# A change to a kernel

A Trainium2 kernel in raw Bass. Each change is traced through the code before it is run; then its result is given, and at the end why.

## The inputs

From the reference program:

~~~python
kernel_name = 'mk_flamingo_gated_d2_seqx_r8_9b3e4b'
~~~

The reference program's inputs, by name, type and shape:

~~~text
x: float32 [16, 128, 256]
ctx_2048: float32 [16, 128, 256]
mask_BxS2_if1: int32 [16, 128]
g_xattn: float32 [2]
g_ffn: float32 [2]
L0_xattn_ln_w: float32 [256]
L0_xattn_ln_b: float32 [256]
L0_xattn_wq: float32 [2048, 256]
L0_xattn_wq_scale: float32 []
L0_xattn_q_in_scale: float32 [256]
L0_xattn_wqx: float32 [2048, 256]
L0_xattn_wqx_scale: float32 []
L0_xattn_qx_in_scale: float32 [256]
L0_xattn_wk: float32 [1024, 256]
L0_xattn_wk_scale: float32 []
L0_xattn_k_in_scale: float32 [256]
L0_xattn_wv: float32 [1024, 256]
L0_xattn_wv_scale: float32 []
L0_xattn_v_in_scale: float32 [256]
L0_xattn_w_kv_x: float32 [2048, 256]
L0_xattn_qln_w: float32 [128]
L0_xattn_qln_b: float32 [128]
L0_xattn_kln_w: float32 [128]
L0_xattn_kln_b: float32 [128]
L0_xattn_qxln_w: float32 [128]
L0_xattn_qxln_b: float32 [128]
L0_xattn_kxln_w: float32 [128]
L0_xattn_kxln_b: float32 [128]
L0_xattn_wproj: float32 [256, 4096]
L0_xattn_proj_w_scale: float32 []
L0_xattn_proj_in_scale: float32 []
L0_xattn_proj_smooth: float32 [4096]
L0_ffn_gate_w: float32 [704, 256]
L0_ffn_up_w: float32 [704, 256]
L0_ffn_down_w: float32 [256, 704]
L0_ffn_gate_s: float32 [704]
L0_ffn_up_s: float32 [704]
L0_ffn_down_s: float32 [256]
L1_xattn_w_q: float32 [256, 256]
L1_xattn_w_k: float32 [64, 256]
L1_xattn_w_v: float32 [64, 256]
L1_xattn_w_o: float32 [256, 256]
L1_xattn_b_o: float32 [256]
L1_ffn_w_gate: float32 [256, 8]
L1_ffn_w1: float32 [8, 256, 1024]
L1_ffn_w2: float32 [8, 1024, 256]
~~~

## The kernel

This version passes the check below. Parts that the changes do not touch are left out, as marked.

~~~python
from contextlib import ExitStack
import numpy as np
import concourse.bass as bass
from concourse import mybir
F32 = mybir.dt.float32
FR = mybir.dt.float32r
BF16 = mybir.dt.bfloat16
I32 = mybir.dt.int32
U32 = mybir.dt.uint32
U16 = mybir.dt.uint16
ALU = mybir.AluOpType
ACT = mybir.ActivationFunctionType
AX = mybir.AxisListType.X
NB = 16
S = 128
# ... lines 16 to 19 left out
N = G * NB
TWO20 = float(2 ** 20)
QMIN = 1.5 * 2.0 ** 14
QMAX = 448.0 * TWO20
# ... lines 24 to 37 left out
    at, n = {}, 0
    for name in SMALL:
        at[name] = n
# ... lines 41 to 45 left out
    def up(self):
        self.n += 1
        return self.sem, 1
    def at(self):
        return self.sem, self.n
def build(nc, x, xctxT, maskT, maskrow, small, wqT, wqxT, wkT, wvT, wkvT, smooth, wprojT, gateT, upT, downT, downs,
# ... lines 52 to 54 left out
    with ctx:
# ... lines 56 to 60 left out
            def sb(name, shape, dt=F32):
                return stack.enter_context(nc.sbuf_tensor(name, shape, dt))
# ... lines 63 to 65 left out
        PA = psum("PA", [128, 1024])
# ... lines 67 to 69 left out
        PO = psum("PO", [128, 2, 512])
        PC = psum("PC", [128, 512])
        PT = PC[:, 256:512].bitcast(BF16)
        POa, POb = PO[:, 0, :], PO[:, 1, :]
        PAh = [PA[:, 0:512], PA[:, 512:1024]]
        sb = sbt(ctx)
# ... lines 76 to 96 left out
        s_act, s_dve, s_pool = sem("act"), sem("dve"), sem("pool")
        acs, vs, ps = Steps(s_act), Steps(s_dve), Steps(s_pool)
# ... lines 99 to 133 left out
        def root_guess(v, bs, signal=None):
            r = slice(bs[0], bs[-1] + 1)
            v.tensor_scalar(rt[:, 0, r], mv[:, r, 1], EPS, None, ALU.add).then_inc(*vs.up())
            v.wait_ge(*vs.at())
            guess(v, rt[:, 0, r], rt[:, 1, r], signal)
        def root_rounds(e, own, bs, last=None):
            r = slice(bs[0], bs[-1] + 1)
            newton(e, own, rt[:, 0, r], rt[:, 1, r], rt[:, 2, r], last)
        def root_shift(v, bs, signal):
            r = slice(bs[0], bs[-1] + 1)
            root_guess(v, bs)
            root_rounds(v, vs, bs)
            v.scalar_tensor_tensor(out=rt[:, 2, r], in0=mv[:, r, 0], scalar=-1.0, in1=rt[:, 1, r],
                                   op0=ALU.mult, op1=ALU.mult).then_inc(signal, 1)
        def scaled(v, src, dst, bs, signal=None):
            for b in bs:
                i = v.tensor_scalar(dst(b), src(b), mv[:, b, 0:1], rt[:, 1, b:b + 1], ALU.subtract, ALU.mult)
            if signal is not None:
                i.then_inc(signal, 1)
            else:
                i.then_inc(*vs.up())
        def scaled_act(a, src, dst, bs, signal):
            for b in bs:
                i = a.activation(dst(b), src(b), ACT.Identity, bias=rt[:, 2, b:b + 1], scale=rt[:, 1, b:b + 1])
            i.then_inc(signal, 1)
        s_x = [sem(f"x{i}") for i in range(4)]
        s_small, s_ident, s_identb, s_th, s_cx = (sem(n) for n in ("small", "ident", "identb", "th", "cx"))
        s_lguess, s_lroot = sem("lguess"), sem("lroot")
        s_lnorm = sem("lnorm")
        att0 = ExitStack()
        sb = sbt(att0)
        XB = sb("XB", [128, 2, 2, NT], BF16)
        CH = sb("CH", [128, 2, NT], FR)
        CL = sb("CL", [128, 2, NT], FR)
        CR = sb("CR", [128, 512])
        QM = [sb(f"QM{i}", [128, 512], BF16) for i in range(2)]
        scq = sb("scq", [128, 4, 2])
        csc = sb("csc", [128, 4, 2])
        WH0 = sb("WH0", [128, 2, 768], FR)
        WL0 = sb("WL0", [128, 2, 768], FR)
        early = ExitStack()
        sb = sbt(early)
        LNT = sb("LNT", [128, 2, 512])
        QS = [sb(f"QS{i}", [128, 512]) for i in range(2)]
        early.close()
        sb = sbt(att0)
        PH1 = sb("PH1", [128, 4, H], FR)
        PLo1 = sb("PLo1", [128, 4, H], FR)
# ... lines 182 to 188 stand in the diff
        WH = [WH0, sb("WH1", [128, 2, 768], FR)]
        WL = [WL0, sb("WL1", [128, 2, 768], FR)]
# ... lines 191 to 204 stand in the diff
        RB = [sb(f"RB{i}", [128, 512], BF16) for i in range(2)]
        RT = sb("RT", [128, 512], FR)
        mx = [sb(f"mx{i}", [128, 4], BF16) for i in range(2)]
        vv = [sb(f"vv{i}", [128, 12]) for i in range(2)]
        yy = [sb(f"yy{i}", [128, 12]) for i in range(2)]
        half = sb("half", [128, 12])
        kinds = ("s_q", "s_qx", "s_k", "s_v")
        scales = ("wqs", "wqxs", "wks", "wvs")
        xc = xctxT.rearrange("(c p) t -> p c t", p=128)
        qa, qb = range(4), range(4, NB)
        s_zact, s_zm, s_zshift, s_zv, s_za = (sem(n) for n in ("zact", "zm", "zshift", "zv", "za"))
        s_qturn, s_lnt, s_qy, s_qm, s_qs, s_q = (sem(n) for n in ("qturn", "lnt", "qy", "qm", "qs", "q"))
        s_c, s_ch, s_ctx = (sem(n) for n in ("c", "ch", "ctx"))
        s_sc, s_sr, s_srv = (sem(n) for n in ("sc", "sr", "srv"))
        s_rsm = [sem("rsm0"), sem("rsm1")]
        s_w, s_w1, s_wsc, s_wmean, s_wcen, s_wh, s_wl, s_w3, s_ph, s_pl = (
            sem(n) for n in ("w", "w1", "wsc", "wmean", "wcen", "wh", "wl", "w3", "ph", "pl"))
        s_proja, s_proj, s_sqa, s_sqb, s_vev, s_red, s_rstd, s_mul, s_Tq, s_T, s_evk = (
            sem(n) for n in ("proja", "proj", "sqa", "sqb", "vev", "red", "rstd", "mul", "Tq", "T", "evk"))
        s_S, s_mx, s_ST, s_ex, s_LO, s_y0, s_ys, s_rb, s_T2, s_rt, s_C, s_add = (
            sem(n) for n in ("S", "mx", "ST", "ex", "LO", "y0", "ys", "rb", "T2", "rt", "C", "add"))
        s_vq, s_tz, s_xf = sem("vq"), sem("tz"), sem("xf")
        def ready_w(g, c):
            if g == 0:
                return (s_w1 if c else s_w), 16 * 6
            return s_w, 16 * (8 + 14 * (g - 1) + 6 * (c + 1))
        def ready_p(g):
            return s_w, 16 * (8 + 14 * g)
        def raws(g):
            return WR[:], PPP[:] if g == 0 else WR[:]
        def high(ap):
            return ap.bitcast(BF16).rearrange("p (n two) -> p n two", two=2)[:, :, 1]
        W_LOAD0, W_SCALE0, W_CENTRE0, W_SPLIT0, W_THIRDS0 = 2, 3, 5, 7, 8
        W_SCALE1, W_CENTRE1, W_SPLIT1, W_THIRDS1, W_PROJ = 9, 11, 13, 14, 17
        def weight_steps(n):
            out_ = []
            for g_ in range(1, G):
                at_ = n - NB * (g_ - 1)
                if at_ in (W_LOAD0, W_SCALE0, W_CENTRE0, W_SPLIT0, W_THIRDS0, W_SCALE1, W_CENTRE1, W_SPLIT1, W_THIRDS1,
                           W_PROJ):
                    out_.append((at_, g_))
            return sorted(out_, reverse=True)
        def quad_at(n):
            return (n // 4 + 1, 2 * (n % 4)) if n < 12 else None
        def sp_weights(sp, g, c):
            offs = [256 * g, 256 * g, 1024 + 128 * g, 128 * g, 128 * g, 128 * g]
            srcs = [(wqT, 0, 256), (wqxT, 256, 256), (wkvT, 512, 128), (wkvT, 640, 128), (wkT, 768, 128), (wvT, 896, 128)]
            if g and c == 0:
                sp.wait_ge(s_pl, g)
            if g and c:
                sp.wait_ge(s_w3, 2 * g + 1)
                sp.wait_ge(s_wl, 2 * g + 1)
            for (w, c0, m), o in zip(srcs, offs):
                sp.dma_start(raws(g)[c][:, c0:c0 + m], w[128 * c:128 * c + 128, o:o + m]).then_inc(
                    s_w1 if g == 0 and c else s_w, 16)
        def sp_proj_weights(sp, g):
            sp.wait_ge(s_w3, 2 * g + 2)
            sp.wait_ge(s_wl, 2 * g + 2)
            for part in range(2):
                r0 = 2048 * part + 256 * g
                sp.dma_start(WR[:, 512 * part:512 * part + 512].rearrange("p (c n) -> p c n", c=2),
                             wprojT[r0:r0 + 256, :].rearrange("(c p) n -> p c n", p=128)).then_inc(s_w, 16)
        def sp_smooth(sp, g):
            if g == 0:
                sp.wait_ge(s_sr, 32)
            if g > 1:
# ... lines 271 to 278 stand in the diff
                sp.wait_ge(s_ctx, i)
            sp.dma_start(CR[:], xc[:, c, 512 * q4:512 * q4 + 512]).then_inc(s_c, 16)
        def sp_attention_0(sp):
            xv = x.rearrange("b p h -> p b h")
            for i in range(4):
                sp.dma_start(X[:, 4 * i:4 * i + 4, :], xv[:, 4 * i:4 * i + 4, :]).then_inc(s_x[i], 16)
            sp_weights(sp, 0, 0)
            sp_weights(sp, 0, 1)
# ... lines 287 to 303 stand in the diff
                    sp_context(sp, 2 * (n // 4 + 1) + n % 4)
        def pe_quad_turn(pe, q4):
            if q4 == 1:
                pe.wait_ge(s_za, 1)
            else:
                pe.wait_ge(s_zv, 1 if q4 == 0 else q4)
            if q4 == 0:
                pe.wait_ge(s_ident, 1)
            if q4 in (1, 2):
                pe.wait_ge(s_lnt, 2 * q4)
            if q4 == 3:
                pe.wait_ge(s_evk, 4)
            for c, bank in ((0, B1), (1, B2)):
                for j in range(4):
                    i = pe.transpose(bank[:, 128 * j:128 * j + 128], z_of(4 * q4 + j)[:, 128 * c:128 * c + 128], identf[:])
                i.then_inc(s_qturn, 1)
        def pe_proj(pe, i):
            g, b = divmod(i, NB)
            wh, wl, wb = WH[g % 2], WL[g % 2], W3[g % 2]
            bs = slice(S * b, S * b + S)
            q4 = b // 4
            if b == 0:
                pe.wait_ge(s_wl, 2 * g + 2)
            if g == 0 and b % 4 == 0:
                pe.wait_ge(s_q, 8 * q4 + 4)
            if i:
                pe.wait_ge(s_sqa, i)
            for k in range(2):
                for c in range(2):
                    pe.matmul(PA[:, 256 * k:256 * k + 256], XQ[:, k, c, bs], wh[:, c, 256 * k:256 * k + 256],
                              start=c == 0, stop=False)
                    t = pe.matmul(PA[:, 256 * k:256 * k + 256], XQ[:, k, c, bs], wl[:, c, 256 * k:256 * k + 256],
                                  start=False, stop=c == 1)
            t.then_inc(s_proja, 1)
            if i:
                pe.wait_ge(s_vev, i)
            if g == 0 and b % 4 == 0:
                pe.wait_ge(s_ctx, 2 * q4 + 2)
            for c in range(2):
                pe.matmul(PA[:, 512:768], CH[:, c, bs], wh[:, c, 512:768], start=c == 0, stop=False)
                pe.matmul(PA[:, 512:768], CH[:, c, bs], wl[:, c, 512:768], start=False, stop=False)
                pe.matmul(PA[:, 512:768], CL[:, c, bs], wh[:, c, 512:768], start=False, stop=c == 1)
            if b == 0:
                pe.wait_ge(s_w3, 2 * g + 2)
            if g == 0 and b % 4 == 0:
                pe.wait_ge(s_q, 8 * q4 + 8)
            for k in range(2):
                for c in range(2):
                    for part in range(3):
                        t = pe.matmul(PA[:, 768 + 128 * k:896 + 128 * k], XB[:, k, c, bs], wb[:, c, part, 128 * k:128 * k + 128],
                                      start=c == 0 and part == 0, stop=c == 1 and part == 2)
            t.then_inc(s_proj, 1)
        def pe_trans(pe, i, turned):
            pe.wait_ge(s_mul, i + 1)
            if turned:
                pe.wait_ge(s_lnt, turned)
            for h in range(6):
                dst = B1[:, 128 * h:128 * h + 128] if h < 4 else B2[:, 128 * (5 - h):128 * (5 - h) + 128]
                t = pe.transpose(dst, QN[i % 4][:, 128 * h:128 * h + 128], identf[:])
                if h == 3:
                    t.then_inc(s_Tq, 1)
            t.then_inc(s_T, 1)
        def pe_scores(pe, i):
            q, k = high(QT[i % 2][:]), high(KT[i % 2][:])
            if i:
                pe.wait_ge(s_ex, i)
            else:
                pe.wait_ge(s_evk, 1)
            for h in range(4):
                t = pe.matmul(SS[:, 128 * h:128 * h + 128], q[:, 128 * h:128 * h + 128],
                              k[:, 128 * (h // 2):128 * (h // 2) + 128], start=True, stop=True)
            t.then_inc(s_S, 1)
        def pe_shifted(pe, i):
            q, k, m = QT[i % 2], KT[i % 2], mx[i % 2]
            pe.wait_ge(s_mx, i + 1)
            for z in range(2):
                pe.matmul(SS[:, 256 * z:256 * z + 256], k[:, 128 * z:128 * z + 128], q[:, 256 * z:256 * z + 256],
                          start=True, stop=False)
                for h in (2 * z, 2 * z + 1):
                    t = pe.matmul(SS[:, 128 * h:128 * h + 128], m[:, h:h + 1].broadcast_to([128, 128]), negib[:],
# ... lines 384 to 390 stand in the diff
            if i:
# ... lines 392 to 398 stand in the diff
            if i:
                pe.wait_ge(s_add, i)
            for h in range(4):
                t = pe.transpose(PT[:, 128 * h:128 * h + 128], RB[i % 2][:, 128 * h:128 * h + 128], identb[:])
            t.then_inc(s_T2, 1)
        def pe_outproj(pe, i):
            g = i // NB
            pe.wait_ge(s_rt, i + 1)
            if i % NB == 0:
                pe.wait_ge(s_pl, g + 1)
            for n, w in enumerate((PH[g % 2], PLo[g % 2])):
                for h in range(4):
                    t = pe.matmul(PC[:, 0:256], RT[:, 128 * h:128 * h + 128], w[:, h, :], start=n == 0 and h == 0,
                                  stop=n == 1 and h == 3)
            t.then_inc(s_C, 1)
        def pe_turn_z(pe, q4):
            pe.wait_ge(s_lnorm, q4 + 1)
            if q4 == 0:
                pe.wait_ge(s_evk, N)
            else:
                pe.wait_ge(s_xf, 2 * q4)
            for c, bank in ((0, B1), (1, B2)):
                for j in range(4):
                    t = pe.transpose(bank[:, 128 * j:128 * j + 128], z_of(4 * q4 + j)[:, 128 * c:128 * c + 128], identf[:])
                t.then_inc(s_tz, 1)
        def pe_attention_0(pe):
            pe_quad_turn(pe, 0)
            pe.wait_ge(s_identb, 2)
            pe_quad_turn(pe, 1)
            for n in range(N + 9):
                if 0 <= n - 6 < N:
                    pe_weigh(pe, n - 6)
                if 0 <= n - 4 < N:
                    pe_trans(pe, n - 4, {4: 6, 8: 8}.get(n))
                if 0 <= n - 5 < N:
                    pe_shifted(pe, n - 5)
                if 0 <= n - 7 < N:
                    pe_turn(pe, n - 7)
                if n < N:
                    pe_proj(pe, n)
                if 0 <= n - 4 < N:
                    pe_scores(pe, n - 4)
                if 0 <= n - 7 < N:
                    pe_outproj(pe, n - 7)
                if n in (3, 7):
                    pe_quad_turn(pe, 2 if n == 3 else 3)
                if N + 5 <= n < N + 8:
                    pe_turn_z(pe, n - N - 5)
# ... lines 447 to 461 left out
            a.activation(QY[i % 3][:], LNT[:, c], ACT.Copy, scale=sc).then_inc(s_qy, 1)
            if i >= 2:
                a.wait_ge(s_q, i - 1)
            a.activation(QM[i % 2][:], LNT[:, c], ACT.Abs, scale=sc).then_inc(s_qm, 1)
        def act_context(a, i):
            q4, c = divmod(i, 2)
            a.wait_ge(s_c, 16 * (i + 1))
            a.activation(CH[:, c, 512 * q4:512 * q4 + 512], CR[:], ACT.Copy).then_inc(s_ch, 1)
        def act_weights_scale(a, c):
            raw = raws(0)[c]
            a.wait_ge(*ready_w(0, c))
            for s0, s1, k in ((0, 256, 0), (256, 512, 1), (768, 896, 2), (896, 1024, 3)):
                t = a.activation(raw[:, s0:s1], raw[:, s0:s1], ACT.Copy, scale=csc[:, k, c:c + 1])
            t.then_inc(s_wsc, 1)
        def act_weights_upper(a, g, c):
            a.wait_ge(s_wcen, 2 * g + c + 1)
            if g > 1 and c == 0:
                a.wait_ge(s_proj, 16 * (g - 2) + 16)
            a.activation(WH[g % 2][:, c], raws(g)[c][:, 0:768], ACT.Copy).then_inc(s_wh, 1)
        def act_weights_proj(a, g):
            a.wait_ge(*ready_p(g))
            if g == 1:
                a.wait_ge(s_q, 32)
            if g > 1:
                a.wait_ge(s_C, 16 * (g - 2) + 16)
            a.activation(PH[g % 2][:].rearrange("p c n -> p (c n)"), WR[:], ACT.Copy).then_inc(s_ph, 1)
        def act_evac(a, i):
            a.wait_ge(s_Tq, i + 1)
            for n, o in (("q", 0), ("qx", 256)):
                a.activation(QT[i % 2][:, o:o + 256], B1[:, o:o + 256], ACT.Identity, bias=col(n + "b"), scale=col(n + "w"))
            a.wait_ge(s_T, i + 1)
            for n, o in (("k", 0), ("kx", 128)):
                t = a.activation(KT[i % 2][:, o:o + 128], B2[:, o:o + 128], ACT.Identity, bias=col(n + "b"), scale=col(n + "w"))
            t.then_inc(s_evk, 1)
        def act_expo(a, i):
            a.wait_ge(s_ST, i + 1)
            a.activation(PP[i % 2], SS[:], ACT.Exp, scale=SC0).then_inc(s_ex, 1)
        def act_turned(a, i):
            a.wait_ge(s_T2, i + 1)
            a.activation(RT[:], PT, ACT.Copy).then_inc(s_rt, 1)
        def act_copy_square(a, i):
            q = QN[i % 4]
            a.wait_ge(s_proja, i + 1)
            a.activation(q[:, 0:512], PA[:, 0:512], ACT.Copy)
            if i:
                a.wait_ge(s_red, i)
            a.activation(SQ[:, 0:512], PA[:, 0:512], ACT.Square).then_inc(s_sqa, 1)
# ... lines 509 to 515 stand in the diff
                a.wait_ge(s_tz, 2 * q4 + c + 1)
                a.activation(XF[:, c, 512 * q4:512 * q4 + 512], bank[:], ACT.Copy).then_inc(s_xf, 1)
        def act_attention_0(a):
# ... lines 519 to 525 stand in the diff
            a.wait_ge(s_sc, 1)
            act_weights_scale(a, 0)
            act_weights_scale(a, 1)
            act_quad_turned(a, 0)
            act_quad_scale(a, 0, 0)
            act_weights_upper(a, 0, 0)
            act_quad_scale(a, 0, 1)
            act_weights_upper(a, 0, 1)
            act_context(a, 1)
            for k in range(8):
                if k < 6:
                    act_quad_scale(a, 0, k + 2)
                if k == 4:
                    a.wait_ge(s_zshift, 1)
                    scaled_act(a, z_of, z_of, range(4, 8), s_za)
            act_weights_proj(a, 0)
            act_quad_turned(a, 1)
            for n in range(N + 9):
                if quad_at(n):
                    q4, k = quad_at(n)
                    act_quad_scale(a, q4, k)
                    act_quad_scale(a, q4, k + 1)
                if 0 <= n - 4 < N:
                    act_evac(a, n - 4)
                if 0 <= n - 5 < N:
                    act_expo(a, n - 5)
                if 0 <= n - 7 < N:
                    act_turned(a, n - 7)
                if n < N:
                    act_copy_square(a, n)
                for at_, g in weight_steps(n):
                    if at_ == W_SPLIT0 or at_ == W_SPLIT1:
                        act_weights_upper(a, g, at_ == W_SPLIT1)
                    if at_ == W_PROJ:
                        act_weights_proj(a, g)
                if n < 12 and 1 <= n % 4 <= 2:
                    act_context(a, 2 * (n // 4 + 1) + n % 4 - 1)
                if n in (3, 7):
                    act_quad_turned(a, 2 if n == 3 else 3)
                if N + 5 <= n < N + 8:
                    act_turn_z(a, n - N - 5)
        def dve_quad_round(v, q4, n):
            i = 8 * q4 + n
            y, m, s_ = QY[i % 3], QM[i % 2], QS[i % 2]
            v.wait_ge(s_qy, i + 1)
            v.tensor_scalar(y[:], y[:], QMAX, -QMAX, ALU.min, ALU.max).then_inc(*vs.up())
            v.wait_ge(s_qm, i + 1)
            v.tensor_scalar(m[:], m[:], QMIN, QMAX, ALU.max, ALU.min).then_inc(*vs.up())
# ... lines 574 to 576 left out
            v.scalar_tensor_tensor(out=s_[:], in0=y[:], scalar=1.0 / TWO20, in1=m[:], op0=ALU.mult, op1=ALU.add).then_inc(s_qs, 1)
# ... lines 578 to 587 left out
        def dve_weights_centre(v, g, c):
            i = 2 * g + c
            v.wait_ge(s_wsc, i + 1)
            if i:
                v.wait_ge(s_wcen, i)
            for h, n in ((0, 4), (5, 2)):
                w_ = raws(g)[c][:, 128 * h:128 * h + 128 * n].rearrange("p (h d) -> p h d", d=128)
                m = wm[:, min(h, 4):min(h, 4) + n]
                v.tensor_reduce(m, w_, AX, ALU.add).then_inc(*vs.up())
                v.wait_ge(*vs.at())
                v.tensor_scalar(m, m, 1.0 / 128, None, ALU.mult).then_inc(s_wmean, 1)
        def dve_weights_lower(v, c):
            v.wait_ge(s_wh, c + 1)
            v.tensor_tensor(WL[0][:, c], raws(0)[c][:, 0:768], WH[0][:, c], ALU.subtract).then_inc(s_wl, 1)
        def dve_maximum(v, i):
            v.wait_ge(s_S, i + 1)
            v.tensor_reduce(mx[i % 2][:], SS[:].rearrange("p (h d) -> p h d", d=128), AX, ALU.max).then_inc(s_mx, 1)
        def dve_add(v, i):
            b = i % NB
            v.wait_ge(s_C, i + 1)
            v.scalar_tensor_tensor(out=X[:, b, :], in0=PC[:, 0:256], scalar=cx[:, 0:1], in1=X[:, b, :], op0=ALU.mult,
                                   op1=ALU.add).then_inc(s_add, 1)
        def dve_reduce(v, i):
            j, h = divmod(i, 2)
            w_ = vv[j % 2]
            v.wait_ge(s_sqb, i + 1)
            v.tensor_reduce(w_[:, 6 * h:6 * h + 6], SQ[:].rearrange("p (h d) -> p h d", d=128), AX, ALU.add).then_inc(s_red, 1)
        def dve_mul(v, i):
            j, h = divmod(i, 2)
            y, q = yy[j % 2], QN[i % 4][:].rearrange("p (h d) -> p h d", d=128)
            if h == 0:
                v.wait_ge(s_rstd, j + 1)
            v.tensor_tensor(q, q, y[:, 6 * h:6 * h + 6].unsqueeze(2).broadcast_to([128, 6, 128]), ALU.mult).then_inc(s_mul, 1)
        def dve_quant(v, i):
            o = PO[:, :, 0:258].rearrange("p z (j d) -> p z j d", d=129)
            v.wait_ge(s_LO, i + 1)
            v.reciprocal(RL[:].rearrange("p (z j) -> p z j", z=2), o[:, :, :, 128]).then_inc(*vs.up())
            v.wait_ge(*vs.at())
            v.tensor_tensor(Y[:].rearrange("p (z j d) -> p z j d", z=2, j=2), o[:, :, :, 0:128],
                            RL[:].rearrange("p (z j) -> p z j", z=2).unsqueeze(3).broadcast_to([128, 2, 2, 128]),
                            ALU.mult).then_inc(s_y0, 1)
            v.wait_ge(s_y0, i + 1)
            v.tensor_scalar(Y[:], Y[:], QMAX, -QMAX, ALU.min, ALU.max).then_inc(*vs.up())
            v.wait_ge(*vs.at())
            if i:
                v.wait_ge(s_rb, i)
            v.tensor_scalar(M[:].bitcast(U16), Y[:].bitcast(U16), 0x7FFF, None, ALU.bitwise_and).then_inc(*vs.up())
            v.wait_ge(*vs.at())
            v.tensor_scalar(M[:], M[:], QMIN, None, ALU.max).then_inc(*vs.up())
            v.wait_ge(*vs.at())
            v.scalar_tensor_tensor(out=YS[:], in0=Y[:], scalar=1.0 / TWO20, in1=M[:], op0=ALU.mult, op1=ALU.add).then_inc(s_ys, 1)
        def dve_attention_0(v):
            v.wait_ge(s_ident, 1)
            v.tensor_copy(identb[:], identf[:]).then_inc(s_identb, 1)
            v.tensor_scalar(negib[:], identf[:], -1.0, None, ALU.mult).then_inc(s_identb, 1)
            v.wait_ge(s_small, 16)
            v.tensor_tensor(cx[:], col("pws"), col("pis"), ALU.mult).then_inc(*vs.up())
            v.wait_ge(*vs.at())
            v.wait_ge(s_th, 1)
            v.tensor_tensor(cx[:], cx[:], th[:, 0:1], ALU.mult).then_inc(s_cx, 1)
            for k in range(4):
                v.reciprocal(scq[:, k, :], sm[:, AT[kinds[k]]:AT[kinds[k]] + 2]).then_inc(*vs.up())
            v.wait_ge(*vs.at())
            for k in range(4):
# ... lines 652 to 657 stand in the diff
            root_shift(v, range(NB), s_zm)
            v.wait_ge(s_zm, 1)
            scaled(v, xr, z_of, qa)
            v.wait_ge(*vs.at())
            moments(v, z_of, qa)
# ... lines 663 to 670 stand in the diff
            dve_weights_lower(v, 1)
            for k in range(8):
                dve_quad_round(v, 0, k)
                if k < 6:
                    dve_norm_rest(v, k)
            for n in range(N + 9):
                if 0 <= n - 5 < N:
                    dve_maximum(v, n - 5)
                if 0 <= n - 8 < N:
                    dve_add(v, n - 8)
                if 0 <= n - 1 < N:
                    dve_reduce(v, n - 1)
                if 0 <= n - 3 < N:
                    dve_mul(v, n - 3)
                if quad_at(n):
                    q4, k = quad_at(n)
                    dve_quad_round(v, q4, k)
                    dve_quad_round(v, q4, k + 1)
                if 0 <= n - 6 < N:
                    dve_quant(v, n - 6)
                for at_, g in weight_steps(n):
                    if at_ == W_CENTRE0 or at_ == W_CENTRE1:
                        dve_weights_centre(v, g, at_ == W_CENTRE1)
                if n == 1:
                    dve_norm_rest(v, 6)
                for q4 in range(3):
                    last = N - NB + 4 * q4 + 3
                    if n == last + 8:
                        v.wait_ge(s_add, last + 1)
                        moments(v, xr, range(4 * q4, 4 * q4 + 4))
                        root_guess(v, range(4 * q4, 4 * q4 + 4), s_lguess)
                    if n == last + 9:
                        v.wait_ge(s_lroot, q4 + 1)
                        scaled(v, xr, z_of, range(4 * q4, 4 * q4 + 4), s_lnorm)
        def pool_quad_round(p, q4, n):
            k, c = divmod(n, 2)
            i = 8 * q4 + n
            ts = slice(512 * q4, 512 * q4 + 512)
            dst = XQ[:, k, c, ts] if k < 2 else XB[:, k - 2, c, ts]
            p.wait_ge(s_qs, i + 1)
            if n == 0:
                p.wait_ge(s_lnt, 2 * q4 + 2)
            p.tensor_tensor(dst, QS[i % 2][:], QM[i % 2][:], ALU.subtract).then_inc(s_q, 1)
        def pool_context(p, i):
            q4, c = divmod(i, 2)
            ts = slice(512 * q4, 512 * q4 + 512)
            p.wait_ge(s_ch, i + 1)
            p.tensor_tensor(CL[:, c, ts], CR[:], CH[:, c, ts], ALU.subtract).then_inc(s_ctx, 1)
        def pool_weights_scale(p, g, c):
            raw = raws(g)[c]
            p.wait_ge(*ready_w(g, c))
            for s0, s1, k in ((0, 256, 0), (256, 512, 1), (768, 896, 2), (896, 1024, 3)):
                t = p.tensor_scalar(raw[:, s0:s1], raw[:, s0:s1], csc[:, k, c:c + 1], None, ALU.mult)
# ... lines 724 to 731 stand in the diff
                p.wait_ge(s_wmean, 2 * i + n_ + 1)
                t = p.tensor_tensor(w_, w_, m.unsqueeze(2).broadcast_to([128, n, 128]), ALU.subtract)
            t.then_inc(s_wcen, 1)
        def pool_weights_lower(p, g, c):
            p.wait_ge(s_wh, 2 * g + c + 1)
            p.tensor_tensor(WL[g % 2][:, c], raws(g)[c][:, 0:768], WH[g % 2][:, c], ALU.subtract).then_inc(s_wl, 1)
        def pool_weights_thirds(p, g, c):
            r = raws(g)[c][:, 768:1024]
            if g > 1 and c == 0:
                p.wait_ge(s_proj, 16 * (g - 2) + 16)
            for part in range(3):
                t = p.tensor_copy(W3[g % 2][:, c, part], r)
                if part == 2:
                    t.then_inc(s_w3, 1)
                else:
                    t.then_inc(*ps.up())
                    p.wait_ge(*ps.at())
                    p.tensor_tensor(r, r, W3[g % 2][:, c, part], ALU.subtract).then_inc(*ps.up())
                    p.wait_ge(*ps.at())
        def pool_weights_proj(p, g):
            p.wait_ge(s_ph, g + 1)
            p.tensor_tensor(PLo[g % 2][:].rearrange("p c n -> p (c n)"), WR[:], PH[g % 2][:].rearrange("p c n -> p (c n)"),
                            ALU.subtract).then_inc(s_pl, 1)
        def pool_rstd(p, i):
            j, h = divmod(i, 2)
            if h:
                v_ = vv[j % 2][:]
                p.wait_ge(s_red, 2 * j + 2)
                p.tensor_scalar(v_, v_, 1.0 / 128, EPS, ALU.mult, ALU.add).then_inc(*ps.up())
                p.wait_ge(*ps.at())
# ... lines 762 to 774 stand in the diff
        def pool_attention_0(p):
            p.memset(identf[:], 0.0).then_inc(*ps.up())
            p.wait_ge(*ps.at())
            p.affine_select(out=identf[:], in_=identf[:], compare_op=ALU.not_equal, fill=1.0, base=0, pattern=[[-1, 128]],
# ... lines 779 to 786 stand in the diff
            pool_weights_centre(p, 0, 1)
            pool_context(p, 1)
            for k in range(8):
                pool_quad_round(p, 0, k)
                if k == 1:
                    pool_weights_thirds(p, 0, 0)
                if k == 3:
                    pool_weights_thirds(p, 0, 1)
            pool_weights_proj(p, 0)
            for n in range(N + 9):
                if 0 <= n - 1 < N:
                    pool_rstd(p, n - 1)
                if quad_at(n):
# ... lines 800 to 807 stand in the diff
                    if at_ == W_SCALE0 or at_ == W_SCALE1:
                        pool_weights_scale(p, g, at_ == W_SCALE1)
                    if at_ == W_CENTRE0 or at_ == W_CENTRE1:
                        pool_weights_centre(p, g, at_ == W_CENTRE1)
                    if at_ == W_SPLIT0 or at_ == W_SPLIT1:
                        pool_weights_lower(p, g, at_ == W_SPLIT1)
                    if at_ == W_THIRDS0 or at_ == W_THIRDS1:
                        pool_weights_thirds(p, g, at_ == W_THIRDS1)
                    if at_ == W_PROJ:
                        pool_weights_proj(p, g)
                if n < 12 and 1 <= n % 4 <= 2:
                    pool_context(p, 2 * (n // 4 + 1) + n % 4 - 1)
                for q4 in range(3):
                    if n == N - NB + 4 * q4 + 11:
                        p.wait_ge(s_lguess, q4 + 1)
                        root_rounds(p, ps, range(4 * q4, 4 * q4 + 4), s_lroot)
        att0.close()
        sb = sbt(ctx)
        LG = sb("LG", [128, NB, E])
        tri = sb("tri", [128, 128], BF16)
        onesb = sb("onesb", [128, 128], BF16)
        order = sb("order", [128, E])
        pcol = sb("pcol", [128, 1])
        bcol = sb("bcol", [128, NB])
        spare = sb("spare", [128, E, 2])
        zrow = nc.dram_tensor("zrow", [NT, H], F32, kind="Internal").ap()
        eout = nc.dram_tensor("eout", [2 * NT, H], F32, kind="Internal").ap()
        kv_stack = ExitStack()
        sb = sbt(kv_stack)
        K6 = sb("K6", [128, G, NT], BF16)
        VS = sb("VS", [128, NB, G, 18])
        MS = sb("MS", [128, NB, 128], BF16)
        mcf = sb("mcf", [128, NB])
        BO = sb("BO", [128, H])
        qsc = nc.dram_tensor("qsc", [3, H, NT], BF16, kind="Internal").ap()
        ksc = nc.dram_tensor("ksc", [3, 64, NT], BF16, kind="Internal").ap()
        QPART = (0, 0, 1, 0, 2, 1)
        KPART = (0, 1, 0, 2, 0, 1)
        NP = len(QPART)
        ffn0 = ExitStack()
        sb = sbt(ffn0)
        DS = sb("DS", [128, H])
        SG = [sb(f"SG{i}", [128, 512]) for i in range(2)]
        HD = [sb(f"HD{i}", [128, NI, 512]) for i in range(2)]
        GR = HD[0][:].rearrange("p n t -> p (n t)")[:, 0:4 * INTER].rearrange("p (w c n) -> p w c n", w=2, c=2)
        XH = sb("XH", [128, 2, NT], FR)
        XL = sb("XL", [128, 2, NT], FR)
        GH = sb("GH", [128, 2, 2, INTER], FR)
# ... lines 856 to 889 left out
        def sp_feed_forward_0(sp):
# ... lines 891 to 896 left out
            sp.dma_start(DS[:], downs.broadcast_to([128, H])).then_inc(s_fd, 16)
# ... lines 898 to 902 left out
            sp.dma_start(mrow, maskrow.broadcast_to([128, NT])).then_inc(s_row, 16)
            sp.dma_start(mcol[:], maskT).then_inc(s_row, 16)
            sp.dma_start(BO[:], bo.broadcast_to([128, H])).then_inc(s_row, 16)
# ... lines 906 to 914 left out
            for half in range(2):
                for z in range(NP):
                    r0 = 64 * half + 8 * z
                    sp.dma_start(K6[r0:r0 + 8, :, :], ksc[KPART[z]].rearrange("(g d) t -> d g t", d=8)).then_inc(s_kg, 16)
# ... lines 919 to 1112 left out
        def dve_masks(v):
# ... lines 1114 to 1119 left out
            v.tensor_tensor(MS[:], mrf.rearrange("p (b m) -> p b m", m=128),
                            caus[:].unsqueeze(1).broadcast_to([128, NB, 128]), ALU.add).then_inc(*vs.up())
# ... lines 1122 to 1150 left out
        def dve_feed_forward_0(v):
# ... lines 1152 to 1159 left out
            v.tensor_tensor(DW[:, 0:5, :], DW[:, 0:5, :], DS[:].unsqueeze(1).broadcast_to([128, 5, H]), ALU.mult)
# ... lines 1161 to 1197 left out
        def pool_layer_root(p, layer, q4):
            p.wait_ge(s_lguess, layer_root_count(layer, q4))
            root_rounds(p, ps, range(4 * q4, 4 * q4 + 4), s_lroot)
        def pool_feed_forward_0(p):
# ... lines 1202 to 1207 left out
            p.memset(caus[:], 0.0).then_inc(*ps.up())
            p.wait_ge(*ps.at())
# ... lines 1210 to 1222 left out
        sb = sbt(att1)
# ... lines 1224 to 1240 left out
        STB = PO[:].rearrange("p a n -> p (a n)")
# ... lines 1242 to 1261 left out
        def sp_attention_1(sp):
# ... lines 1263 to 1266 left out
            for q4 in range(4):
                sp.wait_ge(s_qst[q4], 32)
                for half in range(2):
                    for z in range(NP):
                        r0 = 64 * half + 8 * z
                        src = qsc[QPART[z]].rearrange("(a h d) t -> h d a t", h=2, d=8)[half]
                        sp.dma_start(Q6[r0:r0 + 8, :, 512 * q4:512 * q4 + 512], src[:, :, 512 * q4:512 * q4 + 512]).then_inc(
                            s_qg[q4], 16)
            for n in range(N1 + 14):
                if n == 40:
                    sp.wait_ge(s_rcp, 6)
                    sp.dma_start(eout[0:NT, :].rearrange("(p r) h -> p (r h)", p=128).rearrange("p (n f) -> p n f", f=128),
                                 trif.unsqueeze(1).broadcast_to([128, NT * H // 128 // 128, 128])).then_inc(s_z, 16)
                if n - 2 in NEXT:
                    sp_next_rows(sp, NEXT[n - 2])
        def pe_raw(pe, i):
# ... lines 1283 to 1290 left out
            for half in range(2):
                pe.matmul(PAh[half], identb[:], MS[:, b, :].unsqueeze(1).broadcast_to([128, 4, 128]), start=True, stop=False)
            for n in range(8):
                half, g2, pp = n // 4, n // 2 % 2, n % 2
                r = slice(64 * half, 64 * half + 8)
                t = pe.matmul(PA[:, 128 * n:128 * n + 128], Q6[r, 2 * (g0 + g2) + pp, tok_], K6[r, g0 + g2, tok_],
                              start=False, stop=n % 4 == 3)
            t.then_inc(s_S, 1)
        def pe_shifted_1(pe, i):
# ... lines 1300 to 1303 left out
            for n in range(8):
                pe.matmul(STB[:, 128 * n:128 * n + 128], mx1[i % 2][:, n:n + 1].broadcast_to([128, 128]), negib[:],
# ... lines 1306 to 1313 left out
        def pe_weigh_1(pe, i):
# ... lines 1315 to 1329 left out
            t.then_inc(s_LO, 1)
# ... lines 1331 to 1415 left out
        def act_upper(a, i):
            a.wait_ge(s_sel, i + 1)
            if i >= 2:
                a.wait_ge(s_LO, N + i - 1)
            a.activation(PH1[i % 2][:].rearrange("p a n -> p (a n)"), P1[i % 2][:], ACT.Copy).then_inc(s_hi, 1)
        def act_evac_out(a, u):
            a.wait_ge(s_LO, N + 2 * u + 2)
# ... lines 1423 to 1450 left out
        def dve_maximum_1(v, i):
# ... lines 1452 to 1454 left out
            v.tensor_reduce(mx1[i % 2][:], PA[:].rearrange("p (j m) -> p j m", m=128), AX, ALU.max).then_inc(s_mx, 1)
# ... lines 1456 to 1459 left out
        def dve_normalise(v, u):
# ... lines 1461 to 1467 left out
            v.reciprocal(rl[:], OS[:, :, :, 8]).then_inc(*vs.up())
# ... lines 1469 to 1472 left out
            v.tensor_tensor(o, OS[:, :, :, 0:8], rl[:].unsqueeze(3).broadcast_to([128, 4, 4, 8]), ALU.mult).then_inc(s_y0, 1)
# ... lines 1474 to 1503 left out
        def dve_attention_1(v):
            after_feed_forward_0(v)
            for vp in VP:
                t = v.tensor_scalar(vp[:].rearrange("p g n -> p (g n)"), identf[:, 0:1].broadcast_to([128, 1152]), 0.0, None,
# ... lines 1508 to 1531 left out
        def pool_values(p, b):
# ... lines 1533 to 1536 left out
            if b >= 2:
                p.wait_ge(s_LO, N + 4 * b - 4)
# ... lines 1539 to 1544 left out
        def pool_routing_constants(p):
            p.memset(trif, 1.0).then_inc(*ps.up())
            p.wait_ge(*ps.at())
# ... lines 1548 to 1569 left out
        sb = sbt(moe)
# ... lines 1571 to 1602 left out
        def bc(ap):
            return ap.unsqueeze(2).broadcast_to([128, NB, E])
        def be(ap):
            return ap.unsqueeze(1).broadcast_to([128, NB, E])
# ... lines 1607 to 1735 left out
        def dve_routing(v):
# ... lines 1737 to 1777 left out
            v.reciprocal(SUM, SUM).then_inc(*vs.up())
# ... lines 1779 to 1858 left out
        def pool_experts(p):
            after_attention_1(p)
            p.iota(si[:], pattern=[[1, CAP]], base=0, channel_multiplier=0).then_inc(*ps.up())
            p.wait_ge(*ps.at())
# ... lines 1863 to 1905 left out
_INS = ["x", "xctxT", "maskT", "maskrow", "small", "wqT", "wqxT", "wkT", "wvT", "wkvT", "smooth", "wprojT", "gateT", "upT",
        "downT", "downs", "w1q", "w1k", "w1v", "w1o", "bo", "wgate", "w1", "w2"]
def lay_out(a):
    def tr(n):
        return np.ascontiguousarray(np.asarray(a[n]).T)
    def cols(v, n):
        v = np.asarray(v)
        if v.size == 1:
            return np.broadcast_to(v.reshape(1, 1), (128, 1))
# ... lines 1915 to 1928 left out
    return {"x": np.asarray(a["x"]), "xctxT": np.ascontiguousarray(np.asarray(a["ctx_2048"]).reshape(NT, H).T),
            "maskT": np.ascontiguousarray(mask.T), "maskrow": mask.reshape(1, NT), "small": small,
            "wqT": tr(p0 + "wq"), "wqxT": tr(p0 + "wqx"), "wkT": tr(p0 + "wk"), "wvT": tr(p0 + "wv"),
            "wkvT": tr(p0 + "w_kv_x"), "smooth": np.asarray(a[p0 + "proj_smooth"]).reshape(1, -1),
# ... lines 1933 to 1951 left out
~~~

## The check

Each version is built for the chip and then run in the instruction-level simulator with its race detector on. The run must end, and the outputs must be finite and agree with the reference within bounds. A version can fail by a data race, a semaphore race, a deadlock, NaN or inf, wrong values, a read of memory that it has not written, or a refusal by the build. The simulator fills memory that was never written with NaN and refuses most reads of bytes that still belong to an earlier tile.

## Change 1, to the kernel above

~~~diff
--- before.py
+++ after.py
@@ -182,7 +182,7 @@
         QY = [sb(f"QY{i}", [128, 512], BF16) for i in range(3)]
         rsm_d = nc.dram_tensor("rsm_d", [1, 4096], F32, kind="Internal").ap()
         YS = sb("YS", [128, 512])
-        SR = YS[0:32, 0:128]
+        SR, SRR = YS[0:16, 0:256], YS[0:16, 256:512]
         WR = sb("WR", [128, 1024])
         PPP = sb("PPP", [128, 1024])
         PP = [PPP[:, 0:512], PPP[:, 512:1024]]
@@ -191,14 +191,14 @@
         W3 = [sb(f"W3{i}", [128, 2, 3, 256], BF16) for i in range(2)]
         PH = [sb("PH0", [128, 4, H], FR), PH1]
         PLo = [sb("PLo0", [128, 4, H], FR), PLo1]
-        RSM = [sb(f"RSM{i}", [128, 512]) for i in range(2)]
+        RSM = [sb(f"RSM{i}", [128, 2, 2, 128]) for i in range(2)]
         wm = sb("wm", [128, 6])
         SQ = sb("SQ", [128, 768])
         QN = [sb(f"QN{i}", [128, 768]) for i in range(4)]
         QT = [sb(f"QT{i}", [128, 512]) for i in range(2)]
         KT = [sb(f"KT{i}", [128, 256]) for i in range(2)]
-        V = [sb(f"V{i}", [128, 2, 128]) for i in range(6)]
-        VQ = [sb(f"VQ{i}", [128, 2, 2, 129]) for i in range(2)]
+        V = [sb(f"V{i}", [128, 2, 129]) for i in range(7)]
+        VR1 = [sb(f"VR1{i}", [128, 2, 129]) for i in range(4)]
         RL = sb("RL", [128, 4])
         Y = sb("Y", [128, 512], BF16)
         M = sb("M", [128, 512], BF16)
@@ -271,8 +271,9 @@
                 sp.wait_ge(s_vq, 16 * (g - 2) + 16)
             for part in range(2):
                 r0 = 2048 * part + 256 * g
-                sp.dma_start(RSM[g % 2][:, 256 - 256 * part:512 - 256 * part],
-                             rsm_d[0:1, r0:r0 + 256].broadcast_to([128, 256])).then_inc(s_rsm[g % 2], 16)
+                sp.dma_start(RSM[g % 2][:, :, 1 - part, :],
+                             rsm_d[0:1, r0:r0 + 256].rearrange("a (j d) -> a j d", j=2).broadcast_to([128, 2, 128])).then_inc(
+                                 s_rsm[g % 2], 16)
         def sp_context(sp, i):
             q4, c = divmod(i, 2)
             if i:
@@ -287,17 +288,16 @@
             sp_context(sp, 0)
             sp_context(sp, 1)
             sp.wait_ge(s_srv, 1)
-            sp.dma_start(rsm_d.rearrange("a (c d) -> (a c) d", d=128), SR).then_inc(s_sr, 16)
+            sp.dma_start(rsm_d.rearrange("a (c d) -> (a c) d", d=256), SRR).then_inc(s_sr, 16)
             sp_smooth(sp, 0)
             sp_proj_weights(sp, 0)
             for n in range(N + 9):
                 for at_, g in weight_steps(n):
                     if at_ == W_LOAD0:
                         sp_weights(sp, g, 0)
+                        sp_smooth(sp, g)
                     if at_ == W_THIRDS0:
                         sp_weights(sp, g, 1)
-                    if at_ == W_SCALE1:
-                        sp_smooth(sp, g)
                     if at_ == W_THIRDS1:
                         sp_proj_weights(sp, g)
                 if n < 12 and n % 4 < 2:
@@ -384,7 +384,7 @@
                                   start=False, stop=h % 2 == 1)
             t.then_inc(s_ST, 1)
         def pe_weigh(pe, i):
-            p, v = PP[i % 2], VQ[i % 2]
+            p, v = PP[i % 2], (V[i % 7], VR1[i % 4])
             pe.wait_ge(s_vq, i + 1)
             if i == N - 1:
                 pe.wait_ge(s_ex, N)
@@ -392,7 +392,7 @@
                 pe.wait_ge(s_y0, i)
             for h in range(4):
                 z, j = divmod(h, 2)
-                t = pe.matmul(PO[:, z, 129 * j:129 * j + 129], p[:, 128 * h:128 * h + 128], v[:, 1 - z, j, :], start=True, stop=True)
+                t = pe.matmul(PO[:, z, 129 * j:129 * j + 129], p[:, 128 * h:128 * h + 128], v[j][:, 1 - z, :], start=True, stop=True)
             t.then_inc(s_LO, 1)
         def pe_turn(pe, i):
             pe.wait_ge(s_rb, i + 1)
@@ -509,7 +509,7 @@
             a.wait_ge(s_proj, i + 1)
             a.activation(q[:, 512:768], PA[:, 640:896], ACT.Copy)
             a.activation(SQ[:, 512:768], PA[:, 640:896], ACT.Square).then_inc(s_sqb, 1)
-            a.activation(V[i % 6][:], PA[:, 512:1024].rearrange("p (z d) -> p z d", d=128)[:, ::3, :],
+            a.activation(V[i % 7][:, :, 0:128], PA[:, 512:1024].rearrange("p (z d) -> p z d", d=128)[:, ::3, :],
                          ACT.Copy).then_inc(s_vev, 1)
         def act_turn_z(a, q4):
             for c, bank in ((0, B1), (1, B2)):
@@ -519,7 +519,7 @@
             a.dma_start(sm[:], small).then_inc(s_small, 16)
             a.wait_ge(s_small, 16)
             a.activation(th[:], sm[:, AT["gx0"]:AT["gx0"] + 4], ACT.Tanh).then_inc(s_th, 1)
-            a.dma_start(SR, smooth.rearrange("a (c d) -> (a c) d", d=128)).then_inc(s_sr, 16)
+            a.dma_start(SR, smooth.rearrange("a (c d) -> (a c) d", d=256)).then_inc(s_sr, 16)
             act_context(a, 0)
             a.wait_ge(s_zm, 1)
             scaled_act(a, xr, z_of, qb, s_zact)
@@ -652,6 +652,10 @@
                 v.tensor_scalar(scq[:, k, :], scq[:, k, :], TWO20, None, ALU.mult)
                 t = v.tensor_scalar(csc[:, k, :], sm[:, AT[kinds[k]]:AT[kinds[k]] + 2], col(scales[k]), None, ALU.mult)
             t.then_inc(s_sc, 1)
+            v.wait_ge(s_sr, 16)
+            v.reciprocal(SRR, SR).then_inc(*vs.up())
+            v.wait_ge(*vs.at())
+            v.tensor_tensor(SRR[:, 128:256], SRR[:, 128:256], SR[:, 0:128], ALU.mult).then_inc(s_srv, 1)
             for i in range(4):
                 v.wait_ge(s_x[i], 16)
             moments(v, xr, range(NB))
@@ -663,8 +667,6 @@
             root_guess(v, qa)
             root_rounds(v, vs, qa)
             scaled(v, z_of, z_of, qa, s_zv)
-            v.wait_ge(s_sr, 16)
-            v.reciprocal(SR, SR).then_inc(s_srv, 1)
             dve_weights_centre(v, 0, 0)
             dve_weights_centre(v, 0, 1)
             dve_weights_lower(v, 0)
@@ -724,8 +726,11 @@
             t.then_inc(s_wsc, 1)
         def pool_weights_centre(p, g, c):
             i = 2 * g + c
-            if g:
-                p.wait_ge(s_wsc, i + 1)
+            p.wait_ge(s_wsc, i + 1)
+            if c == 0:
+                p.wait_ge(s_rsm[g % 2], 32 * (g // 2 + 1))
+            w_ = raws(g)[c][:, 512:1024].rearrange("p (h d) -> p h d", d=128)[:, ::3, :]
+            p.tensor_tensor(w_, w_, RSM[g % 2][:, 0], ALU.mult).then_inc(*ps.up())
             for n_, (h, n) in enumerate(((0, 4), (5, 2))):
                 w_ = raws(g)[c][:, 128 * h:128 * h + 128 * n].rearrange("p (h d) -> p h d", d=128)
                 m = wm[:, min(h, 4):min(h, 4) + n]
@@ -762,13 +767,10 @@
                 p.tensor_tensor(yy[j % 2][:], v_, half[:], ALU.pow).then_inc(s_rstd, 1)
         def pool_values_scaled(p, i):
             g = i // NB
-            if i % NB == 0:
-                p.wait_ge(s_rsm[g % 2], 32 * (g // 2 + 1))
             p.wait_ge(s_vev, i + 1)
-            if i >= 2:
-                p.wait_ge(s_LO, i - 1)
-            p.tensor_tensor(VQ[i % 2][:, :, :, 0:128], V[i % 6][:].unsqueeze(2).broadcast_to([128, 2, 2, 128]),
-                            RSM[g % 2][:].rearrange("p (z j d) -> p z j d", z=2, j=2), ALU.mult).then_inc(s_vq, 1)
+            if i >= 4:
+                p.wait_ge(s_LO, i - 3)
+            p.tensor_tensor(VR1[i % 4][:, :, 0:128], V[i % 7][:, :, 0:128], RSM[g % 2][:, 1], ALU.mult).then_inc(s_vq, 1)
         def pool_rounded(p, i):
             p.wait_ge(s_ys, i + 1)
             p.tensor_tensor(RB[i % 2][:], YS[:], M[:], ALU.subtract).then_inc(s_rb, 1)
@@ -779,8 +781,8 @@
                             channel_multiplier=1).then_inc(s_ident, 1)
             p.memset(half[:], -0.5).then_inc(*ps.up())
             p.wait_ge(*ps.at())
-            for v_ in VQ:
-                p.memset(v_[:, :, :, 128:129], 1.0 / TWO20).then_inc(*ps.up())
+            for v_ in V + VR1:
+                p.memset(v_[:, :, 128:129], 1.0 / TWO20).then_inc(*ps.up())
             p.wait_ge(*ps.at())
             pool_context(p, 0)
             pool_weights_centre(p, 0, 0)
@@ -800,8 +802,8 @@
                     q4, k = quad_at(n)
                     pool_quad_round(p, q4, k)
                     pool_quad_round(p, q4, k + 1)
-                if 0 <= n - 5 < N:
-                    pool_values_scaled(p, n - 5)
+                if 0 <= n - 3 < N:
+                    pool_values_scaled(p, n - 3)
                 if 0 <= n - 6 < N:
                     pool_rounded(p, n - 6)
                 for at_, g in weight_steps(n):
~~~

### Trace

1. The diff in order.
- SR and the new SRR are `YS[0:16, 0:256]` and `YS[0:16, 256:512]`.
- RSM becomes [128, 2(j), 2(z), 128], still 2 KiB each.
- V becomes seven tiles of [128, 2, 129]. VQ goes and four VR1 tiles of [128, 2, 129] come.
- `sp_smooth` writes a strided RSM view. SRR goes to rsm_d as 16 rows of 256. `sp_smooth(sp, g)` moves from step 9 to step 2.
- `pe_weigh` reads `V[i % 7]` for j=0 and `VR1[i % 4]` for j=1.
- ACT writes `V[i % 7][:, :, 0:128]`, and its smooth load is 16 by 256.
- DVE computes reciprocals and a ratio into SRR, earlier than before.
- `pool_weights_centre` waits on s_wsc and s_rsm and multiplies the value columns by `RSM[:, 0]`.
- `pool_values_scaled` makes VR1 two steps earlier. The memsets fill column 128 of eleven tiles.

2. Arithmetic of the ratio. smooth is indexed 2048\*part + 256\*g + 128\*j + d, so row 8\*part + g holds j=0 in columns 0:128 and j=1 in 128:256. `v.reciprocal(SRR, SR)` gives 1/s0 and 1/s1; the next instruction makes the second half s0/s1. The weights carry 1/s0, so V is v/s0, and VR1 is v/s0 \* s0/s1 = v/s1. These are the two products that VQ held.

3. Does z agree? Old part 0 went to columns 256:512, z=1; the new target is index `1 - part` = 1. In the weights, `[:, ::3, :]` over four blocks from 512 selects 512:640 and 896:1024. `pe_proj` sends these to PA 512:640 and 896:1024, exactly the blocks ACT copies into V. `v[j][:, 1 - z, :]` replaces `v[:, 1 - z, j, :]`. Index for index it matches.

4. The SRR chain. ACT's load brings s_sr to 16, and DVE waits 16 before reading SR. The in-place multiply follows `v.wait_ge(*vs.at())`, and both inputs start at partition 0. It alone raises s_srv, after which SP stores SRR and s_sr reaches 32. The store cannot help meet DVE's wait for 16, because it is issued only after s_srv. `sp_smooth(sp, 0)` waits 32 before reading rsm_d. YS is later overwritten by `dve_quant`; the store is complete by then through s_sr, s_rsm, Pool's centring, s_wcen and the split that DVE waits for.

5. Does the early Pool wait on s_rsm[0] deadlock? SP first passes `sp_context(sp, 1)`, which needs s_ctx 1. `pool_context(p, 0)` comes before the centring on Pool, and needs ACT's `act_context(a, 0)`, which stands before ACT's wait on s_zm. s_srv needs DVE to pass s_ident, s_small, s_th and s_sr 16. s_ident precedes the centring on Pool, and the others come from ACT's first lines. SP then loads RSM[0] before `sp_proj_weights` can stall it. ACT's s_wsc needs only s_sc and the weight loads. No cycle exists.

6. The multiply's hazards. DVE's reduces cover 0:512 and 640:896, while the multiply writes 512:640 and 896:1024. Pool's subtractions also cover only the DVE ranges. The byte sets are disjoint, so the missing wait after the multiply costs nothing there. Before it, the s_wsc wait covers ACT's scaling at g=0, whose ready_w wait also covers the DMA. At g≥1 it waits for Pool's own scaling.

7. After it, who reads? ACT's upper copy waits s_wcen, raised by Pool's last subtraction. The Trainium skill's GPSIMD reference says each core starts the next instruction only after finishing its share of the previous one, and completion needs all eight cores, so this increment also implies the multiply. Pool's thirds read 896:1024. At g=0, `pool_quad_round` first waits s_qs, and DVE reached those rounds after both lower splits waited s_wh. At g≥1, `pool_weights_lower` at 7 or 13 waits s_wh before thirds at 8 or 14. Different cores are therefore no hazard either.

8. RSM reuse. For g=2, step 18, SP waits s_vq 16. Pool issues value 15 at n=18; it is the last reader of RSM[0] for g=0, and the centring multiplies preceded it. Centring of g=2 is at step 21 and waits 32\*(1+1)=64. g=1 waits 32 on the other semaphore. For the last group the same formulas give values through 16(g-2)+15. s_w totals stay unchanged because these loads increment s_rsm only. Is SP stuck before the new position? `sp_weights(sp, g, 0)` waits s_pl g, which Pool raises at step 16(g-1)+1; loading is at 16(g-1)+2. It closes.

9. V slots. ACT writes V[7%7] for i=7 after s_proj 8. PE issued `pe_weigh(1)` before `pe_proj(7)`, and weigh(0) one step earlier. The skill's tensor page says matmuls complete in program order, so slot 0 is free of PE reads; Pool's read of it preceded s_vq 1. A middle trip, i=20: s_proj 21 implies weigh(14), while the old owner is 13. At i=N-1 the old owner is N-8 and weigh(N-7) is implied.

10. VR1 slots. Value 4 waits `s_LO` 1, so weigh(0), the old owner, is complete. Value 20 waits 17, hence weigh(16). Value N-1 waits N-4, hence weigh(N-5). Pool at step n waits for weigh(n-7), which is PE's step n-1 and needs s_vq n-6, exponentials from ACT's step n-2 and s_y0 from DVE's step n-2. All point backwards, so moving values to n-3 creates no cycle. Its input s_vev comes from ACT's step n-3.

11. First writes. Columns 128 of V and VR1 are filled by Pool memsets and waited before anything else; the ACT copy covers only 0:128. PE waits s_vq i+1, whose Pool instruction waits s_vev i+1, so both operands are complete. Denominator columns hold 1/TWO20 in both, as VQ did. LNT and QS occupy 8 KiB, which PH1 and PLo1 fill exactly, so V does not alias them.

12. Legality and space. The RSM DMA has matching [128, 2, 128] sides with 512-byte runs; rsm_d viewed with d=256 is [16, 256]. Pool operands are all SBUF. PE output is 258 columns in one bank for each z. V plus VR1 takes 11\*1032 = 11352 bytes against 6144 + 4128 = 10272, a growth of 1080 before padding. The total, and the waits with which later stages reuse the closed region, are in left-out lines.

13. Values. Folding 1/s0 before the high/low split and the three bf16 parts keeps the relative precision of the split. Only last-bit differences precede the e4m3-like rounding; a few flips are possible.

14. Nothing found fails. The riskiest new access is Pool's unwaited multiply on the value columns, closed for its readers by s_wcen followed by `a.wait_ge(s_wcen, 2 * g + c + 1)` and the s_wh waits. Residual doubt lies in unseen space and in the reuse of the shifted region. The forecast is a pass.

Verdict before the run: it passes the check (chance of passing: 83 in 100).

### Result

The version passed the check. It also gave the right result on a Trainium2 chip.

## Why change 1 passed

A near version failed with a data race:

~~~text
RaceCondition: Single-core race (core 0)
READ(WR) without proper synchronization with prior op WRITE(WR) which is Pool instruction #21, but this READ is only synchronized with Pool instructions through #7.
Prior Instruction I-21017 :  PL TensorTensor wait:S[s_rsm0]>=32 out=[dt.float32@WR_set+512:[[1024, 128], [384, 2], [1, 128]]] in=[dt.float32@WR_set+512:[[1024, 128], [384, 2], [1, 128]], dt.float32@RSM0_set:[[512, 128], [1, 256]]] op=AluOpType.mult  update:S[s_pool]++1
[cut]
~~~

From that version to this one:

~~~diff
--- before.py
+++ after.py
@@ -727,6 +727,5 @@
         def pool_weights_centre(p, g, c):
             i = 2 * g + c
-            if g:
-                p.wait_ge(s_wsc, i + 1)
+            p.wait_ge(s_wsc, i + 1)
             if c == 0:
                 p.wait_ge(s_rsm[g % 2], 32 * (g // 2 + 1))
~~~

The easiest place to break is the entry of `pool_weights_centre` at g=0. The first Pool access there is now the multiply of columns 512:640 and 896:1024. ACT's `act_weights_scale` reads and rewrites 896:1024 in place. The old entry could skip s_wsc at g=0: its first WR access was a subtraction behind `p.wait_ge(s_wmean, 2 * i + n_ + 1)`, and DVE raises s_wmean only after its own wait on s_wsc. The multiply comes before that wait, and s_rsm says that the smooth rows landed, not that ACT's scaling is done. `p.wait_ge(s_wsc, i + 1)`, now unconditional, orders it after ACT's scaling and, through ACT's `ready_w` wait, after the weight loads.

The near version kept `if g:`. Its message names the Pool TensorTensor with only `S[s_rsm0]>=32` as wait, writing WR from 512 as two blocks of 128 at step 384, which are those columns. The other party is cut; it is likely ACT's scaling read of 896:1024. DVE's reduces cover 0:512 and 640:896 and do not overlap. The deciding rule comes from the code and message: a new in-place access to what another engine wrote needs, ahead of it, a wait that covers that writer, on its semaphore or through another engine.

The trace in hindsight. The forecast was right. Step 6 decided it: it places the s_wsc wait before the multiply and ties it to ACT's scaling and the load. Step 14 ranks the readers after the multiply first; the near run shows the entry wait was the tender side.
Step 5, "needs only s_sc and the weight loads", is false: ACT first passes `a.wait_ge(s_zm, 1)`, raised by DVE's `root_shift`; still no cycle.
Step 7, "Pool's thirds read 896:1024", is true but gives only the multiplied part: `r` is 768:1024.
Step 8, "which Pool raises at step 16(g-1)+1", fails for g=1: `pool_weights_proj(p, 0)` precedes the loop.
The pass settles step 12's space doubt, step 13's rounding doubt and the left-out later waits for the simulator; the chip result was also right.

To carry over. When a new in-place operation is put ahead of an engine's first wait in a routine, check that a wait ahead of it covers the previous writer, in the first group too, where the old order came only through a later wait.
